# A change to a kernel

A Trainium2 kernel in raw Bass. Each change is traced through the code before it is run; then its result is given, and at the end why.

## The inputs

The reference program's inputs, by name, type and shape:

~~~text
L0_attn_x: float32 [16, 256, 256]
L0_attn_W_in: float32 [9248, 256]
L0_attn_conv_w: float32 [512, 1, 4]
L0_attn_conv_b: float32 [512]
L0_attn_A_log: float32 [32]
L0_attn_D_param: float32 [512]
L0_attn_dt_bias: float32 [32]
L0_attn_W_out: float32 [256, 512]
L0_ffn_gate_w: float32 [8, 256]
L0_ffn_w_up: float32 [704, 256]
L0_ffn_w_gate: float32 [704, 256]
L0_ffn_w_down: float32 [256, 704]
L0_ffn_up_A: float32 [8, 16, 256]
L0_ffn_up_B: float32 [8, 704, 16]
L0_ffn_gate_A: float32 [8, 16, 256]
L0_ffn_gate_B: float32 [8, 704, 16]
L0_ffn_down_A: float32 [8, 16, 704]
L0_ffn_down_B: float32 [8, 256, 16]
~~~

## The kernel

This version passes the check below. Parts that the changes do not touch are left out, as marked.

~~~python
import math
from contextlib import ExitStack
import concourse.bass as bass
from concourse import mybir
F32 = mybir.dt.float32
F32R = mybir.dt.float32r
ACT = mybir.ActivationFunctionType
ALU = mybir.AluOpType
AX_X = mybir.AxisListType.X
P = 128
SEQS, SEQ, DM = 16, 256, 256
TOK = SEQS * SEQ
TILES = TOK // P
KT = DM // P
H, HD, N = 32, 16, 128
DI = H * HD
CT = DI // P
TAPS = 4
GH = 4
GROUPS = H // GH
GCH = GH * HD
CPS = SEQ // P
BLK = 512
NBLK = TOK // BLK
TPB = BLK // P
E, R = 8, 16
# ... lines 27 to 32 left out
def f32(ap):
    return ap.bitcast(F32)
class Scope:
    over = []
    def __init__(self, nc, ctx, stage):
        self.nc, self.ctx, self.stage = nc, ctx, stage
    def sb(self, name, shape, dt=F32):
        return self.ctx.enter_context(self.nc.sbuf_tensor(f"{self.stage}_{name}", shape, dt))
    def bank(self, name):
        return self.ctx.enter_context(self.nc.psum_tensor(f"{self.stage}_{name}", [P, 512], F32))
    def sem(self, name):
        made = self.nc.alloc_semaphore(f"{self.stage}_{name}")
        self.over.append(made)
        return made
def three_passes(pe, out, wh, wl, xh, xl, start, stop, skip=False):
    pe.matmul(out, wh, xh, start=start, stop=False, skip_group_check=skip)
    pe.matmul(out, wh, xl, start=False, stop=False, skip_group_check=skip)
    return pe.matmul(out, wl, xh, start=False, stop=stop, skip_group_check=skip)
def at_least(eng, sem, value):
    if not isinstance(value, int) or value > 0:
        eng.wait_ge(sem, value)
# ... lines 54 to 68 left out
def stage_load_and_moments(nc, d, keep):
    with ExitStack() as ctx:
        sc = Scope(nc, ctx, "ln1")
        x_sb, mean, rstd = keep["x"], keep["mean"], keep["rstd"]
        st = sc.sb("st", [P, TILES, 6])
        al = slice(None)
        weights = Weights(sc, "w", [("val", keep["wv_h"], keep["wv_l"],
                                     [((al, al, slice(0, DI)), d["w_val"]),
                                      ((al, al, slice(DI, DI + 2 * H)), d["w_dt"])])])
        x_in = [sc.sem(f"x_in{c}") for c in range(8)]
# ... lines 79 to 104 left out
def stage_values(nc, d, keep):
    with ExitStack() as ctx:
        sc = Scope(nc, ctx, "val")
        x_sb, mean, rstd, xh, xl, dt_raw = (keep[n] for n in ("x", "mean", "rstd", "xh", "xl", "dt"))
        w_h, w_l = keep["wv_h"], keep["wv_l"]
# ... lines 110 to 121 left out
        small_in, pad_ready = sc.sem("small_in"), sc.sem("pad_ready")
# ... lines 123 to 143 left out
        def live(n):
            return not isinstance(n, int) or 0 <= n < SEQS
# ... lines 146 to 185 left out
        def _(pe):
            pe.wait_ge(small_in, 64)
            def slot(s, k):
# ... lines 189 to 197 left out
                if live(n):
                    pe.wait_ge(xlo_done, n + 1)
                    cols = bass.ds(n * SEQ, SEQ)
# ... lines 201 to 225 left out
        def _(act):
            act.wait_ge(pad_ready, 2)
            act.wait_ge(small_in, 64)
            def slot(s, k):
# ... lines 230 to 235 left out
                if live(n):
# ... lines 237 to 240 left out
                    for b in range(2):
# ... lines 242 to 244 left out
                        for ct in (2 * b, 2 * b + 1):
                            last = act.activation(acc[j][:, ct, :], ps_v[b][:, (ct % 2) * SEQ:(ct % 2 + 1) * SEQ],
                                                  ACT.Identity, bias=conv_b[:, ct:ct + 1],
                                                  scale=taps[:, ct, TAPS - 1:TAPS])
# ... lines 249 to 259 left out
                if live(m - 1):
                    o, kk = m - 1, 1 - k
# ... lines 262 to 266 left out
        def _(v):
# ... lines 268 to 274 left out
            def slot(s, k):
                n = s - 1
                if starts(s):
                    v.wait_ge(xhi_done, s + 1)
                    cols = bass.ds(s * SEQ, SEQ)
# ... lines 280 to 293 left out
                if live(s - 3):
                    o, kk = s - 3, 1 - k
# ... lines 296 to 301 left out
def stage_decay(nc, d, keep):
    with ExitStack() as ctx:
        sc = Scope(nc, ctx, "dec")
        dt, cumT = keep["dt"], keep["cumT"]
        az, ex, cum, carry = (sc.sb(n, [2 * H, TOK // 2]) for n in ("az", "ex", "cum", "carry"))
        a_log, na, ident = sc.sb("a_log", [2 * H, 1]), sc.sb("na", [2 * H, 1]), sc.sb("ident", [2 * H, 2 * H])
        ps = [sc.bank(f"ps{b}") for b in range(2)]
        small_in, ones, carry_ready, a_exp, na_done = (
            sc.sem(n) for n in ("small_in", "ones", "carry_ready", "a_exp", "na_done"))
        az_done, ex_done, ln_done, sp_done, ld_done, cum_done, tr_done, cumT_done, cum_out = (
            sc.sem(n) for n in ("az_done", "ex_done", "ln_done", "sp_done", "ld_done", "cum_done",
                                "tr_done", "cumT_done", "cum_out"))
        CH = 4
        W = TOK // 2 // CH
        HALF = TOK // 4 // P
        part = [slice(c * W, (c + 1) * W) for c in range(CH)]
        block = ctx.enter_context(nc.Block())
        @block.sync
        def _(sp):
            sp.dma_start(a_log[:], d["a_log"]).then_inc(small_in, 16)
            sp.dma_start(ident[:], d["ident"][0:2 * H, 0:2 * H]).then_inc(small_in, 16)
            by_parity = d["cum"].rearrange("h (s two l) -> two h s l", two=2, l=SEQ)
            pairs = W // SEQ
# ... lines 325 to 339 left out
        def _(act):
            for c in range(CH):
                act.wait_ge(az_done, c + 1)
                act.activation(ex[:, part[c]], az[:, part[c]], ACT.Exp).then_inc(ex_done, 1)
            act.wait_ge(small_in, 32)
            act.activation(na[:], a_log[:], ACT.Exp).then_inc(a_exp, 1)
            for c in range(CH):
                act.wait_ge(ex_done, c + 1)
                act.activation(ex[:, part[c]], ex[:, part[c]], ACT.Ln, bias=1.0).then_inc(ln_done, 1)
            act.wait_ge(na_done, 1)
            for c in range(CH):
                act.wait_ge(sp_done, c + 1)
                act.activation(dt[:, part[c]], dt[:, part[c]], ACT.Copy, scale=na[:, 0:1]).then_inc(ld_done, 1)
        @block.vector
        def _(v):
            for c in range(CH):
                v.scalar_tensor_tensor(az[:, part[c]], dt[:, part[c]], -1.0, dt[:, part[c]],
                                       ALU.mult, ALU.min).then_inc(az_done, 1)
            v.wait_ge(a_exp, 1)
            v.tensor_scalar(na[:], na[:], -1.0, None, ALU.mult).then_inc(na_done, 1)
            v.wait_ge(carry_ready, 1)
            for c in range(CH + 1):
                if c < CH:
                    v.wait_ge(ln_done, c + 1)
                    v.scalar_tensor_tensor(dt[:, part[c]], dt[:, part[c]], 0.0, ex[:, part[c]],
                                           ALU.max, ALU.add).then_inc(sp_done, 1)
                if c >= 1:
                    v.wait_ge(ld_done, c)
                    v.tensor_tensor_scan(cum[:, part[c - 1]], carry[:, part[c - 1]], dt[:, part[c - 1]], 0.0,
                                         ALU.mult, ALU.add).then_inc(cum_done, 1)
# ... lines 370 to 379 stand in the diff
            for b in range(2):
                for t in range(HALF):
                    col = (b * HALF + t) * P
                    if col % W == 0:
                        pe.wait_ge(cum_done, col // W + 1)
                    last = pe.transpose(ps[b][:, t * 2 * H:(t + 1) * 2 * H], cum[:, col:col + P], ident[:])
                last.then_inc(tr_done, 1)
# ... lines 387 to 497 stand in the diff
                pool.memset(f32(vp[k][:]), 0.0).then_inc(zeroed, 1)
            weights.zero(pool)
# ... lines 500 to 663 stand in the diff
        self.items = items
        self.raws = [sc.sb(f"{name}_{label}", list(hi.shape)) for label, hi, _, _ in items]
        self.loaded = [sc.sem(f"{name}_{label}_loaded") for label, _, _, _ in items]
        self.zeroed, self.hi_done, self.lo_done = (
            sc.sem(f"{name}_{n}") for n in ("zeroed", "hi_done", "lo_done"))
    def zero(self, pool):
        for raw in self.raws:
            pool.memset(raw[:], 0.0).then_inc(self.zeroed, 1)
    def load(self, sp):
        for i, (_, _, _, loads) in enumerate(self.items):
            sp.wait_ge(self.zeroed, i + 1)
            for where, src in loads:
                sp.dma_start(self.raws[i][where], src).then_inc(self.loaded[i], 16)
    def split_hi(self, act, first=0, end=None):
        for i, (_, hi, _, loads) in list(enumerate(self.items))[first:end]:
            act.wait_ge(self.loaded[i], 16 * len(loads))
            act.activation(hi[:], self.raws[i][:], ACT.Copy).then_inc(self.hi_done, 1)
    def split_lo(self, eng):
        for i, (_, hi, lo, _) in enumerate(self.items):
            eng.wait_ge(self.hi_done, i + 1)
            eng.tensor_tensor(lo[:], self.raws[i][:], f32(hi[:]), ALU.subtract).then_inc(self.lo_done, 1)
def stage_mixer_out(nc, d, keep):
    with ExitStack() as ctx:
        sc = Scope(nc, ctx, "out")
        x_sb, mean, rstd, xh, xl = (keep[n] for n in ("x", "mean", "rstd", "xh", "xl"))
        wg_h, wg_l = keep["wg_h"], keep["wg_l"]
        wo_h, wo_l = (sc.sb(n, [P, CT, DM], F32R) for n in ("wo_h", "wo_l"))
        every = (slice(None), slice(None), slice(None))
        weights = Weights(sc, "w", [("out", wo_h, wo_l, [(every, d["w_out"])])])
        st = sc.sb("st", [P, TILES, 6])
        yb = [sc.sb(f"yb{k}", [P, CT, BLK]) for k in range(2)]
        sg = [sc.sb(f"sg{ct}", [P, BLK]) for ct in range(CT)]
        u_h = [sc.sb(f"u_h{k}", [P, CT, BLK], F32R) for k in range(2)]
        u_l = [sc.sb(f"u_l{k}", [P, CT, BLK], F32R) for k in range(2)]
        ps_g = [sc.bank(f"ps_g{ct}") for ct in range(CT)]
        ps_o = [sc.bank(f"ps_o{b}") for b in range(2)]
        y_in = [sc.sem(f"y_in{k}") for k in range(2)]
        g_done, sg_done, u_done, uh_done, ul_done = (
            sc.sem(n) for n in ("g_done", "sg_done", "u_done", "uh_done", "ul_done"))
        o_done, x_done, stats_done, step, var_ready, root_done, rstd_done, x_out = (
            sc.sem(n) for n in ("o_done", "x_done", "stats_done", "step", "var_ready", "root_done",
                                "rstd_done", "x_out"))
        block = ctx.enter_context(nc.Block())
        def slots(eng, slot):
            for n in range(2):
                slot(n, n % 2)
            with eng.Fori(1, NBLK // 2) as q:
                for k in range(2):
                    slot(q * 2 + k, k)
            for n in range(NBLK, NBLK + 2):
                slot(n, n % 2)
        def live(n):
            return not isinstance(n, int) or 0 <= n < NBLK
        @block.sync
        def _(sp):
            weights.load(sp)
            y_view = d["y"].rearrange("(c f s) r l -> f r c s l", c=CT, f=2)
            def slot(n, k):
                if live(n):
                    at_least(sp, ul_done, CT * (n - 1))
                    for half in range(2):
                        rows = slice(half * GCH, (half + 1) * GCH)
                        for ct in range(CT):
                            sp.dma_start(yb[k][rows, ct, :].rearrange("p (s l) -> p s l", l=SEQ),
                                         y_view[half, :, ct, bass.ds(n * 2, 2), :]).then_inc(y_in[k], 16)
                if live(n - 2):
                    sp.wait_ge(x_done, 2 * (n - 1))
                    sp.dma_start(d["x1"][:, bass.ds((n - 2) * TPB, TPB), :],
                                 x_sb[:, bass.ds((n - 2) * TPB, TPB), :]).then_inc(x_out, 16)
            slots(sp, slot)
            sp.wait_ge(x_out, 16 * NBLK)
        @block.tensor
        def _(pe):
            def slot(n, k):
                m = n - 1
                if live(n):
                    for ct in range(CT):
                        at_least(pe, sg_done, CT * (n - 1) + ct + 1)
                        for kt in range(KT):
                            last = three_passes(pe, ps_g[ct][:], wg_h[:, kt, ct * P:(ct + 1) * P],
# ... lines 744 to 747 left out
                if live(m):
                    if isinstance(n, int) and n == 1:
                        pe.wait_ge(weights.lo_done, 1)
# ... lines 751 to 762 left out
        def _(act):
            weights.split_hi(act)
            def slot(n, k):
                if live(n):
# ... lines 767 to 770 left out
                    for ct in range(CT):
                        act.wait_ge(u_done, CT * n + ct + 1)
                        at_least(act, o_done, 2 * (n - 1))
                        act.activation(u_h[k][:, ct, :], yb[k][:, ct, :], ACT.Copy).then_inc(uh_done, 1)
            slots(act, slot)
            act.wait_ge(var_ready, 1)
            act.activation(rstd[:], rstd[:], ACT.Sqrt).then_inc(root_done, 1)
        @block.gpsimd
        def _(pool):
            weights.zero(pool)
            def slot(n, k):
                if live(n):
                    pool.wait_ge(y_in[k], 64 * (n - k) + 128)
                    for ct in range(CT):
                        pool.wait_ge(sg_done, CT * n + ct + 1)
                        pool.tensor_tensor(yb[k][:, ct, :], yb[k][:, ct, :], sg[ct][:], ALU.mult
                                           ).then_inc(u_done, 1)
            slots(pool, slot)
        @block.vector
        def _(v):
            weights.split_lo(v)
            def slot(n, k):
                m = n - 1
                if live(n):
                    for ct in range(CT):
                        v.wait_ge(uh_done, CT * n + ct + 1)
                        v.tensor_tensor(u_l[k][:, ct, :], yb[k][:, ct, :], f32(u_h[k][:, ct, :]), ALU.subtract
                                        ).then_inc(ul_done, 1)
                if live(m):
                    for b in range(2):
                        v.wait_ge(o_done, 2 * m + b + 1)
                        two = bass.ds(m * TPB + 2 * b, 2)
                        v.tensor_tensor(x_sb[:, two, :], ps_o[b][:].rearrange("p (q d) -> p q d", q=2),
                                        x_sb[:, two, :], ALU.add).then_inc(x_done, 1)
                    for q in range(TPB):
                        v.wait_ge(x_done, 2 * m + q // 2 + 1)
                        one = bass.ds(m * TPB + q, 1)
                        v.bn_stats(st[:, one, :].rearrange("p o s -> p (o s)"),
                                   x_sb[:, one, :].rearrange("p o d -> p (o d)")).then_inc(stats_done, 1)
            slots(v, slot)
            finish_moments(v, st, mean, rstd, stats_done, step, var_ready, root_done, rstd_done)
def stage_route(nc, d, keep, expert_weights):
    with ExitStack() as ctx:
        sc = Scope(nc, ctx, "rt")
        x_sb, mean, rstd = keep["x"], keep["mean"], keep["rstd"]
        wr_h, wr_l = (sc.sb(n, [P, KT, P], F32R) for n in ("wr_h", "wr_l"))
        weights = Weights(sc, "w", [("route", wr_h, wr_l, [((slice(None), slice(None), slice(0, E)), d["w_route"])])]
# ... lines 818 to 836 left out
        small_in = sc.sem("small_in")
        xn_ready, tr_done, hi_done, lo_done, l_done, lT_done, lt_done, lg_done = (
            sc.sem(n) for n in ("xn_ready", "tr_done", "hi_done", "lo_done", "l_done", "lT_done",
                                "lt_done", "lg_done"))
        x2_out = [sc.sem(f"x2_out{k}") for k in range(2)]
        step, top_done, topT_done, mx_done, soft_exp, soft_done, hotT_done, hot_copied, out = (
            sc.sem(n) for n in ("step", "top_done", "topT_done", "mx_done", "soft_exp", "soft_done",
                                "hotT_done", "hot_copied", "out"))
        block = ctx.enter_context(nc.Block())
        def slots(eng, slot, side=None):
# ... lines 847 to 859 left out
        def live(n):
            return not isinstance(n, int) or 0 <= n < NBLK
        @block.sync
        def _(sp):
            sp.dma_start(ident[:], d["ident"]).then_inc(small_in, 16)
            sp.dma_start(rank[:], d["rank"]).then_inc(small_in, 16)
# ... lines 866 to 1017 left out
        for part, place in (("h", xh), ("l", xl)):
# ... lines 1019 to 1038 left out
def stage_experts(nc, d, w):
    with ExitStack() as ctx:
        sc = Scope(nc, ctx, "ffn")
# ... lines 1042 to 1065 left out
        x2_in, msk_in, w_in, x1_in, out_done = (
# ... lines 1067 to 1080 left out
        def walk(eng, step):
            def blocks(n, k):
                for h in range(HT):
                    step(n, h, k)
            for n in range(2):
                blocks(n, n % 2)
            with eng.Fori(1, NBLK // 2 - 1) as q:
                for k in range(2):
                    blocks(q * 2 + k, k)
            for n in range(NBLK - 2, NBLK + 1):
                blocks(n, n % 2)
        def live(n, end):
            return not isinstance(n, int) or 0 <= n < end
        @block.sync
        def _(sp):
            def load(n, k):
                cols = bass.ds(n * BLK, BLK)
                at_least(sp, ug0_done, HT * (n - 1))
                for dst, src in ((x2h, "x2h"), (x2l, "x2l")):
                    sp.dma_start(f32(dst[k][:]), d[src][bass.ds(n, 1)].rearrange("n p k l -> p (n k) l")
                                 ).then_inc(x2_in[k], 16)
                at_least(sp, zp_done, 2 * (n - 1))
                for r in range(2):
                    sp.dma_start(msk[k][:, r, :], d["hot"][r * E:(r + 1) * E, cols].unsqueeze(1)
                                 .broadcast_to([E, R, BLK])).then_inc(msk_in[k], 16)
                at_least(sp, chf_done, 2 * HT * (n - 1))
                sp.dma_start(wbc[k][:], d["soft"][:, cols].partition_broadcast(P)).then_inc(w_in[k], 16)
            def store(n, k):
                for b in range(2):
                    sp.wait_ge(fin_evac, 2 * n + b + 1)
                    sp.dma_start(d["out"][bass.ds(n * 2 + b, 1)].rearrange("s (c p) d -> p (s c) d", p=P),
                                 xo[k][:, 2 * b:2 * b + 2, :]).then_inc(out_done[k], 16)
# ... lines 1113 to 1133 left out
        def _(pe):
# ... lines 1135 to 1155 left out
            def step(n, h, k):
# ... lines 1157 to 1177 left out
                if live(c - 1, STEPS):
                    hh = (h - 1) % HT
                    nn, kk = (n, k) if h >= 1 else (n - 1, 1 - k)
# ... lines 1181 to 1239 left out
        def _(pool):
# ... lines 1241 to 1245 left out
            def step(n, h, k):
# ... lines 1247 to 1252 left out
                if live(c - 1, STEPS):
                    j = (h - 1) % 2
                    kk = k if h >= 1 else 1 - k
# ... lines 1256 to 1269 left out
        def _(v):
            def masked_ax(n, k, parts):
                for a in parts:
                    b = a % 2
                    mask = msk[k][:, 0, :] if a < 2 else mdif[:]
# ... lines 1275 to 1282 left out
            def step(n, h, k):
# ... lines 1284 to 1290 left out
                if h == 2 and live(n - 1, NBLK):
                    m, kk = n - 1, 1 - k
# ... lines 1293 to 1297 left out
                if h == 4 and live(n - 1, NBLK):
                    m, kk = n - 1, 1 - k
                    v.wait_ge(x1_in[kk], 8 * (m - kk) + 16)
                    for b in range(2):
                        v.wait_ge(fin_done, 2 * m + b + 1)
                        two = xo[kk][:, 2 * b:2 * b + 2, :]
# ... lines 1304 to 1311 left out
                if h == 3 and live(n - 1, NBLK):
                    v.wait_ge(zh_done, n)
                    v.tensor_tensor(z_l[:], z_f[0][:], f32(z_h[:]), ALU.subtract).then_inc(zl_done, 1)
# ... lines 1315 to 1319 left out
                if live(c, STEPS):
                    v.wait_ge(s0_done, c + 1)
                    v.tensor_tensor(ch_f[0][j][:], ps_g[j][:], ch_f[0][j][:], ALU.mult).then_inc(p0_done, 1)
                if live(c - 1, STEPS):
                    v.wait_ge(s1_done, c)
                    v.tensor_tensor(ch_f[1][1 - j][:], ps_g[1 - j][:], ch_f[1][1 - j][:], ALU.mult
                                    ).then_inc(p1_done, 1)
            v.wait_ge(msk_in[0], 32)
            masked_ax(0, 0, (0, 1))
            walk(v, step)
def program(nc, d):
    before = len(Scope.over)
    with ExitStack() as whole:
        sm = Scope(nc, whole, "m")
# ... lines 1334 to 1345 stand in the diff
                    for n in ("wv_h", "wv_l"):
                        keep[n] = se.sb(n, [P, KT, DI + P], F32R)
                    stage_load_and_moments(nc, d, keep)
                    stage_values(nc, d, keep)
                    stage_decay(nc, d, keep)
                nc.clear_and_free_semaphores(Scope.over[before:])
                nc.all_engine_barrier()
# ... lines 1353 to 1359 stand in the diff
def kernel(**inputs):
    import numpy as np
    import concourse.bacc as bacc
    from concourse.bass_utils import run_bass_kernel_spmd
    a = {n[3:]: np.asarray(v) for n, v in inputs.items()}
    w = a["attn_W_in"]
    bc = w[2 * DI:2 * DI + 2 * H * N].reshape(2, H, N, KT, P)
    def by_k(m):
        return np.ascontiguousarray(m.T.reshape(-1, P, m.shape[0]).transpose(1, 0, 2))
    arrays = {
        "x": a["attn_x"],
        "w_val": by_k(w[:DI]),
# ... lines 1372 to 1406 left out
~~~

## The check

Each version is built for the chip and then run in the instruction-level simulator with its race detector on. The run must end, and the outputs must be finite and agree with the reference within bounds. A version can fail by a data race, a semaphore race, a deadlock, NaN or inf, wrong values, a read of memory that it has not written, or a refusal by the build. The simulator fills memory that was never written with NaN and refuses most reads of bytes that still belong to an earlier tile.

## Change 1, to the kernel above

~~~diff
--- before.py
+++ after.py
@@ -370,10 +370,10 @@
             for b in range(2):
                 v.wait_ge(tr_done, b + 1)
                 for c in range(CPS):
-                    v.tensor_copy(cumT[:, b * 16:(b + 1) * 16, :].rearrange(
-                                      "p (s two c) h -> p s two c h", two=2, c=CPS)[:, :, :, c, :],
-                                  ps[b][:].rearrange("p (s c two h) -> p s c two h", c=CPS, two=2, h=H)[:, :, c, :, :]
-                                  ).then_inc(cumT_done, 1)
+                    v.tensor_scalar(cumT[:, b * 16:(b + 1) * 16, :].rearrange(
+                                        "p (s two c) h -> p s two c h", two=2, c=CPS)[:, :, :, c, :],
+                                    ps[b][:].rearrange("p (s c two h) -> p s c two h", c=CPS, two=2, h=H)[:, :, c, :, :],
+                                    -1.0, None, ALU.mult).then_inc(cumT_done, 1)
         @block.tensor
         def _(pe):
             pe.wait_ge(small_in, 32)
@@ -387,111 +387,87 @@
 def stage_mixer(nc, d, keep):
     with ExitStack() as ctx:
         sc = Scope(nc, ctx, "mix")
-        xh, xl, cumT = (keep[n] for n in ("xh", "xl", "cumT"))
+        xh, xl, ncumT = (keep[n] for n in ("xh", "xl", "cumT"))
         mask = sc.sb("mask", [P, P])
         weights = Weights(sc, "gate", [("w", keep["wg_h"], keep["wg_l"],
                                         [((slice(None), slice(None), slice(None)), d["w_gate"])])])
         w_raw = [sc.sb(f"w_raw{j}", [P, KT, 2 * N]) for j in range(GH)]
         w_h = [sc.sb(f"w_h{j}", [P, KT, 2 * N], F32R) for j in range(GH)]
         w_l = [sc.sb(f"w_l{j}", [P, KT, 2 * N], F32R) for j in range(GH)]
-        cum = [sc.sb(f"cum{k}", [P, GH, SEQ]) for k in range(2)]
-        vst = [sc.sb(f"vst{k}", [P, CPS, GCH]) for k in range(2)]
-        vp = [sc.sb(f"vp{k}", [P, CPS, GH, 2, GCH], F32R) for k in range(2)]
+        cum = [sc.sb(f"cum{k}", [P, GH, BLK]) for k in range(3)]
+        vst = [sc.sb(f"vst{k}", [P, TPB, GCH]) for k in range(2)]
+        vp = [sc.sb(f"vp{k}", [P, TPB, GH, 2, GCH], F32R) for k in range(2)]
         d_param = sc.sb("d_param", [GCH, GROUPS])
-        vT = [sc.sb(f"vT{k}", [GCH, SEQ]) for k in range(2)]
-        dv = [sc.sb(f"dv{k}", [GCH, SEQ]) for k in range(2)]
-        y_lo = sc.sb("y_lo", [GCH, SEQ])
+        vT = [sc.sb(f"vT{k}", [GCH, BLK]) for k in range(2)]
+        yst = [sc.sb(f"yst{k}", [GCH, BLK]) for k in range(2)]
         LW = SEQ + P
-        dec = [sc.sb(f"dec{k}", [P, GH, LW]) for k in range(2)]
-        hl = [sc.sb(f"hl{k}", [P, P]) for k in range(2)]
-        bc = [sc.sb(f"bc{k}", [P, 2, 2 * SEQ], F32R) for k in range(2)]
-        m_f = [sc.sb(f"m_f{k}", [P, LW]) for k in range(2)]
-        m_h = [sc.sb(f"m_h{k}", [P, LW], F32R) for k in range(4)]
-        m_l = [sc.sb(f"m_l{k}", [P, LW], F32R) for k in range(4)]
-        yst = [sc.sb(f"yst{k}", [GCH, SEQ]) for k in range(2)]
-        ps_p = [sc.bank(f"ps_p{k}") for k in range(4)]
-        ps_c = [sc.bank(f"ps_c{k}") for k in range(2)]
+        dec = [sc.sb(f"dec{k}", [P, 2, LW]) for k in range(3)]
+        bc = [sc.sb(f"bc{k}", [P, 2, 2, BLK], F32R) for k in range(2)]
+        m_h = [sc.sb(f"m_h{k}", [P, 2, LW], F32R) for k in range(2)]
+        m_l = [sc.sb(f"m_l{k}", [P, 2, LW], F32R) for k in range(2)]
+        ps_p = [ctx.enter_context(nc.psum_tensor(f"mix_ps_p{k}", [P, 2, BLK], F32)) for k in range(2)]
+        ps_c = ctx.enter_context(nc.psum_tensor("mix_ps_c", [P, 2, BLK], F32))
         ps_y = [sc.bank(f"ps_y{k}") for k in range(2)]
         small_in, zeroed = sc.sem("small_in"), sc.sem("zeroed")
+        w_in = [sc.sem(f"w_in{j}") for j in range(GH)]
+        cum_in = [sc.sem(f"cum_in{k}") for k in range(3)]
+        v_in = [sc.sem(f"v_in{k}") for k in range(2)]
         vT_in = [sc.sem(f"vT_in{k}") for k in range(2)]
-        dv_done, ylo_done, yhi_done = sc.sem("dv_done"), sc.sem("ylo_done"), sc.sem("yhi_done")
-        w_in = [sc.sem(f"w_in{j}") for j in range(GH)]
-        cum_in = [sc.sem(f"cum_in{k}") for k in range(2)]
-        v_in = [sc.sem(f"v_in{k}") for k in range(2)]
         y_out = [sc.sem(f"y_out{k}") for k in range(2)]
-        w_hi, w_lo, hl_done, own_done = (sc.sem(n) for n in ("w_hi", "w_lo", "hl_done", "own_done"))
-        dif_done, msk_done, vh_done, vp_done = (
-            sc.sem(n) for n in ("dif_done", "msk_done", "vh_done", "vp_done"))
-        p_done, bh_done, bl_done, c_done, exp_done = (
-            sc.sem(n) for n in ("p_done", "bh_done", "bl_done", "c_done", "exp_done"))
-        mt_done, mh_done, ml_done, pv_done, y_evac = (
-            sc.sem(n) for n in ("mt_done", "mh_done", "ml_done", "pv_done", "y_evac"))
-        ITERS = GROUPS * SEQS
+        w_hi, w_lo = sc.sem("w_hi"), sc.sem("w_lo")
+        dif_done, msk_done, exp_done, vh_done, vp_done = (
+            sc.sem(n) for n in ("dif_done", "msk_done", "exp_done", "vh_done", "vp_done"))
+        p_done, bh_done, bl_done, c_done = (sc.sem(n) for n in ("p_done", "bh_done", "bl_done", "c_done"))
+        mt_done, mh_done, ml_done, pv_done, yl_done, y_evac = (
+            sc.sem(n) for n in ("mt_done", "mh_done", "ml_done", "pv_done", "yl_done", "y_evac"))
+        ITERS = GROUPS * NBLK
         UNITS = GH * ITERS
         block = ctx.enter_context(nc.Block())
-        def walk(eng, iteration, after_first=None, last=None):
-            pairs = SEQS // 2 - (1 if last else 0)
-            def end_of_group(g):
-                if last:
-                    s = SEQS - 2
-                    iteration(g * SEQS + s, g, s, 0)
-                    last(g * SEQS + s + 1, g, s + 1, 1)
-            for i in range(4):
-                if after_first and i == 2:
-                    after_first(0)
-                iteration(i, 0, i, i % 2)
-            with eng.Fori(2, pairs) as q:
-                for k in range(2):
-                    iteration(q * 2 + k, 0, q * 2 + k, k)
-            end_of_group(0)
-            with eng.Fori(1, GROUPS) as g:
-                if after_first:
-                    for k in range(2):
-                        iteration(g * SEQS + k, g, k, k)
-                    after_first(g)
-                with eng.Fori(1 if after_first else 0, pairs) as q:
-                    for k in range(2):
-                        s = q * 2 + k
-                        iteration(g * SEQS + s, g, s, k)
-                end_of_group(g)
-            for i in range(ITERS, ITERS + 4):
-                iteration(i, GROUPS - 1, i, i % 2)
-        def live(n, end):
-            return not isinstance(n, int) or 0 <= n < end
+        def place(t):
+            i = t // GH
+            return i, i // NBLK, i % NBLK, t % GH
         @block.sync
         def _(sp):
             def load_weights(g):
                 for j in range(GH):
-                    at_least(sp, w_lo, g * GH + j - GH + 1)
-                    sp.dma_start(w_raw[j][:], d["w_bc"][bass.ds((g % GROUPS) * GH + j, 1)].rearrange("h p k n -> p (h k) n")
-                                 ).then_inc(w_in[j], 16)
-            def iteration(i, g, s, k):
-                if live(i, ITERS):
-                    at_least(sp, msk_done, i - 1)
-                    sp.dma_start(cum[k][:], d["cum"][bass.ds(g * GH, GH), bass.ds(s * SEQ, SEQ)]
-                                 .partition_broadcast(P)).then_inc(cum_in[k], 16)
-                    at_least(sp, vp_done, i - 1)
-                    sp.dma_start(vst[k][:], d["val"][bass.ds(s, 1), :, :, bass.ds(g * GCH, GCH)]
-                                 .rearrange("s p c q -> p (s c) q")).then_inc(v_in[k], 16)
-                    at_least(sp, dv_done, i - 1)
-                    sp.dma_start(vT[k][:], d["vT"][bass.ds(g * GCH, GCH), bass.ds(s * SEQ, SEQ)]
-                                 ).then_inc(vT_in[k], 16)
-                if live(i - 3, ITERS):
-                    sp.wait_ge(y_evac, i - 2)
-                    sp.dma_start(d["y"][bass.ds(i - 3, 1)].rearrange("i c l -> (i c) l"), yst[1 - k][:]
-                                 ).then_inc(y_out[1 - k], 16)
-            def next_weights(g):
-                load_weights(g + 1)
-                if isinstance(g, int):
-                    weights.load(sp)
+                    at_least(sp, w_lo, (g - 1) * GH + j + 1)
+                    sp.dma_start(w_raw[j][:], d["w_bc"][g * GH + j]).then_inc(w_in[j], 16)
+            def load(i):
+                g, q, k = i // NBLK, i % NBLK, i % 2
+                at_least(sp, dif_done, GH * (i - 2))
+                sp.dma_start(cum[i % 3][:], d["cum"][g * GH:(g + 1) * GH, q * BLK:(q + 1) * BLK]
+                             .partition_broadcast(P)).then_inc(cum_in[i % 3], 16)
+                at_least(sp, vp_done, i - 1)
+                for s in range(2):
+                    sp.dma_start(vst[k][:, CPS * s:CPS * (s + 1), :],
+                                 d["val"][2 * q + s, :, :, g * GCH:(g + 1) * GCH]).then_inc(v_in[k], 16)
+            def load_vT(i):
+                g, q, k = i // NBLK, i % NBLK, i % 2
+                at_least(sp, yl_done, i - 1)
+                sp.dma_start(vT[k][:], d["vT"][g * GCH:(g + 1) * GCH, q * BLK:(q + 1) * BLK]
+                             ).then_inc(vT_in[k], 16)
+            def store(i):
+                g, q, k = i // NBLK, i % NBLK, i % 2
+                first = g * SEQS + 2 * q
+                sp.wait_ge(y_evac, i + 1)
+                sp.dma_start(d["y"][first:first + 2].rearrange("s c l -> c s l"),
+                             yst[k][:].rearrange("c (s l) -> c s l", s=2)).then_inc(y_out[k], 16)
             load_weights(0)
             sp.dma_start(mask[:], d["mask"]).then_inc(small_in, 16)
             sp.dma_start(d_param[:], d["d_param"]).then_inc(small_in, 16)
-            walk(sp, iteration, next_weights)
+            for i in range(ITERS + 3):
+                if i < ITERS:
+                    load(i)
+                if 1 <= i <= ITERS:
+                    load_vT(i - 1)
+                if i % NBLK == 2 and i // NBLK + 1 < GROUPS:
+                    load_weights(i // NBLK + 1)
+                if i == NBLK:
+                    weights.load(sp)
+                if i >= 3:
+                    store(i - 3)
             for k in range(2):
                 sp.wait_ge(y_out[k], 16 * (ITERS // 2))
-            for j in range(GH):
-                sp.wait_ge(w_in[j], 16 * (GROUPS + 1))
         @block.gpsimd
         def _(pool):
             for k in range(2):
@@ -500,164 +476,152 @@
             pool.wait_ge(zeroed, 2)
             pool.wait_ge(small_in, 32)
             def diag(k, part):
-                return bass.AP(vp[k], part * GCH, [[CPS * GH * P, P], [GH * P, CPS], [P + HD, GH], [1, HD]])
-            def iteration(i, g, s, k):
-                if live(i, ITERS):
-                    pool.wait_ge(cum_in[k], 8 * (i - k) + 16)
-                    at_least(pool, mt_done, GH * (i - 1))
+                return bass.AP(vp[k], part * GCH, [[TPB * GH * P, P], [GH * P, TPB], [P + HD, GH], [1, HD]])
+            for t in range(UNITS):
+                i, g, q, j = place(t)
+                k = i % 2
+                if j == 0:
+                    pool.wait_ge(cum_in[i % 3], 16 * (i // 3 + 1))
+                at_least(pool, mt_done, t - 2)
+                for s in range(2):
                     for c in range(CPS):
-                        row = cumT[:, bass.ds(s * CPS + c, 1), bass.ds(g * GH, GH)].rearrange("p o h -> p (o h)")
-                        w = SEQ if c == 0 else P
-                        pool.tensor_tensor(dec[k][:, :, c * SEQ:c * SEQ + w], cum[k][:, :, c * P:c * P + w],
-                                           row.unsqueeze(2).broadcast_to([P, GH, w]), ALU.subtract
-                                           ).then_inc(dif_done, 1)
-                    pool.wait_ge(dif_done, 2 * i + 2)
-                    pool.wait_ge(v_in[k], 8 * (i - k) + 16)
+                        tile = (2 * q + s) * CPS + c
+                        w = SEQ - c * P
+                        last = pool.tensor_scalar(
+                            dec[t % 3][:, s, c * SEQ:c * SEQ + w], cum[i % 3][:, j, s * SEQ + c * P:(s + 1) * SEQ],
+                            ncumT[:, tile, g * GH + j:g * GH + j + 1], 1.0, ALU.add, ALU.mult)
+                last.then_inc(dif_done, 1)
+                pool.wait_ge(dif_done, t + 1)
+                tri = dec[t % 3][:].rearrange("p s (b l) -> p s b l", l=P)[:, :, 0:3:2, :]
+                pool.tensor_tensor(tri, tri, mask[:].unsqueeze(1).unsqueeze(1).broadcast_to([P, 2, 2, P]),
+                                   ALU.add).then_inc(msk_done, 1)
+                if j == 0:
+                    pool.wait_ge(v_in[k], 32 * (i // 2 + 1))
                     at_least(pool, pv_done, GH * (i - 1))
-                    tri = dec[k][:].rearrange("p h (b l) -> p h b l", l=P)[:, :, 0:3:2, :]
-                    pool.tensor_tensor(tri, tri, mask[:].unsqueeze(1).unsqueeze(1).broadcast_to([P, GH, 2, P]),
-                                       ALU.add).then_inc(msk_done, 1)
                     v4 = vst[k][:].rearrange("p c (h q) -> p c h q", q=HD)
                     pool.tensor_copy(diag(k, 0), v4).then_inc(vh_done, 1)
                     pool.wait_ge(vh_done, i + 1)
                     pool.tensor_tensor(diag(k, 1), v4, diag(k, 0).bitcast(F32), ALU.subtract
                                        ).then_inc(vp_done, 1)
-            walk(pool, iteration)
         @block.tensor
         def _(pe):
             pe.wait_ge(zeroed, 2)
-            def iteration(i, g, s, k):
-                cols = None
-                for j in range(GH):
-                    t = i * GH + j
-                    if live(i, ITERS):
-                        pe.wait_ge(w_lo, g * GH + j + 1)
-                        at_least(pe, bl_done, t - 3)
-                        cols = bass.ds(s * SEQ, SEQ)
-                        for b in range(2):
-                            for kt in range(KT):
-                                last = three_passes(
-                                    pe, ps_p[j][:, b * SEQ:(b + 1) * SEQ],
-                                    w_h[j][:, kt, b * N:(b + 1) * N], w_l[j][:, kt, b * N:(b + 1) * N],
-                                    xh[:, kt, cols], xl[:, kt, cols], kt == 0, kt == KT - 1)
-                        last.then_inc(p_done, 1)
-                    if live(t - 2, UNITS):
-                        pe.wait_ge(bl_done, t - 1)
-                        at_least(pe, mt_done, t - 3)
-                        hi, lo = bc[j % 2][:, 0, :], bc[j % 2][:, 1, :]
-                        three_passes(pe, ps_c[j % 2][:, 0:SEQ], hi[:, 0:P], lo[:, 0:P],
-                                     hi[:, SEQ:], lo[:, SEQ:], True, True)
-                        pe.matmul(ps_c[j % 2][:, SEQ:], hi[:, P:SEQ], bc[j % 2][:, :, SEQ + P:],
-                                  start=True, stop=False, skip_group_check=True)
-                        pe.matmul(ps_c[j % 2][:, SEQ:LW], lo[:, P:SEQ], hi[:, SEQ + P:],
-                                  start=False, stop=True, skip_group_check=True).then_inc(c_done, 1)
-                    if live(t - 4, UNITS):
-                        n, o = i - 1, 1 - k
-                        if j == 0:
-                            pe.wait_ge(vp_done, n + 1)
-                            at_least(pe, y_evac, n - 1)
-                        pe.wait_ge(ml_done, t - 3)
-                        for c in range(CPS):
-                            seen = slice(c * P, SEQ)
-                            mine = slice(c * SEQ, c * SEQ + SEQ - c * P)
-                            pe.matmul(ps_y[o][:, seen], vp[o][:, c, j, :, :].rearrange("p h q -> p (h q)"),
-                                      m_h[j][:, mine], start=(j == 0 and c == 0), stop=False,
-                                      skip_group_check=True)
-                            last = pe.matmul(ps_y[o][0:GCH, seen], vp[o][:, c, j, 0, :], m_l[j][:, mine],
-                                             start=False, stop=(j == GH - 1 and c == CPS - 1),
-                                             skip_group_check=True)
-                        last.then_inc(pv_done, 1)
-            walk(pe, iteration)
+            def project(t):
+                i, g, q, j = place(t)
+                if q == 0:
+                    pe.wait_ge(w_lo, g * GH + j + 1)
+                cols = slice(q * BLK, (q + 1) * BLK)
+                for b in range(2):
+                    for kt in range(KT):
+                        last = three_passes(pe, ps_p[t % 2][:, b, :], w_h[j][:, kt, b * N:(b + 1) * N],
+                                            w_l[j][:, kt, b * N:(b + 1) * N], xh[:, kt, cols], xl[:, kt, cols],
+                                            kt == 0, kt == KT - 1)
+                last.then_inc(p_done, 1)
+            def scores(t):
+                pe.wait_ge(bl_done, t + 1)
+                at_least(pe, ml_done, t)
+                for s in range(2):
+                    for c in range(CPS):
+                        own = slice(s * SEQ + c * P, s * SEQ + (c + 1) * P)
+                        seen = slice(s * SEQ + c * P, (s + 1) * SEQ)
+                        hi, lo = bc[t % 2][:, 0, :, :], bc[t % 2][:, 1, :, :]
+                        last = three_passes(pe, ps_c[:, s, c * SEQ:c * SEQ + SEQ - c * P], hi[:, 0, own], lo[:, 0, own],
+                                            hi[:, 1, seen], lo[:, 1, seen], True, True)
+                last.then_inc(c_done, 1)
+            def values(t):
+                i, g, q, j = place(t)
+                o = i % 2
+                if j == 0:
+                    pe.wait_ge(vp_done, i + 1)
+                    at_least(pe, y_evac, i - 1)
+                for s in range(2):
+                    for c in range(CPS):
+                        seen = slice(s * SEQ + c * P, (s + 1) * SEQ)
+                        mine = slice(c * SEQ, c * SEQ + SEQ - c * P)
+                        pe.matmul(ps_y[o][:, seen], vp[o][:, s * CPS + c, j, :, :].rearrange("p h q -> p (h q)"),
+                                  m_h[t % 2][:, s, mine], start=(j == 0 and s == 0 and c == 0), stop=False,
+                                  skip_group_check=True)
+                        last = pe.matmul(ps_y[o][0:GCH, seen], vp[o][:, s * CPS + c, j, 0, :], m_l[t % 2][:, s, mine],
+                                         start=False, stop=(j == GH - 1 and s == 1 and c == CPS - 1),
+                                         skip_group_check=True)
+                last.then_inc(pv_done, 1)
+            for t in range(UNITS + 3):
+                if t < UNITS:
+                    project(t)
+                if t == UNITS + 1:
+                    pe.wait_ge(ml_done, UNITS - 1)
+                if t == UNITS + 2:
+                    pe.wait_ge(ml_done, UNITS)
+                if t >= 3:
+                    values(t - 3)
+                if 1 <= t <= UNITS:
+                    scores(t - 1)
         @block.scalar
         def _(act):
             act.wait_ge(small_in, 32)
             def split_weights(g, j):
                 act.wait_ge(w_in[j], g * 16 + 16)
                 act.activation(w_h[j][:], w_raw[j][:], ACT.Copy).then_inc(w_hi, 1)
-            def last(i, g, s, k):
-                iteration(i, g, s, k, True)
-            def iteration(i, g, s, k, last=False):
-                if live(i - 2, ITERS):
-                    act.wait_ge(pv_done, GH * (i - 1))
-                    at_least(act, y_evac, i - 2)
-                    act.activation(y_lo[:], ps_y[k][GCH:, 0:SEQ], ACT.Copy).then_inc(ylo_done, 1)
-                for j in range(GH):
-                    t = i * GH + j
-                    if live(t - 3, UNITS):
-                        r = (j + 1) % 4
-                        act.wait_ge(mt_done, t - 2)
-                        at_least(act, pv_done, t - 6)
-                        act.activation(m_h[r][:], m_f[(j + 1) % 2][:], ACT.Copy).then_inc(mh_done, 1)
-                    if live(t - 2, UNITS):
-                        act.wait_ge(c_done, t - 1)
-                        at_least(act, own_done, t - 3)
-                        act.activation(hl[j % 2][:], ps_c[j % 2][:, LW:], ACT.Copy).then_inc(hl_done, 1)
-                    if live(i, ITERS):
-                        act.wait_ge(p_done, t + 1)
-                        at_least(act, c_done, t - 1)
-                        if j == 3:
-                            act.wait_ge(vT_in[k], 8 * (i - k) + 16)
-                            at_least(act, yhi_done, i - 1)
-                        act.activation(bc[j % 2][:, 0, :], ps_p[j][:], ACT.Copy).then_inc(bh_done, 1)
-                        if j < 2:
-                            act.wait_ge(msk_done, i + 1)
-                            half = dec[k][:, 2 * j:2 * j + 2, :]
-                            act.activation(half, half, ACT.Exp).then_inc(exp_done, 1)
-                        if last:
-                            split_weights(g + 1, j)
-                        if j == 3:
-                            act.activation(dv[k][:], vT[k][:], ACT.Copy, scale=d_param[:, bass.ds(g, 1)]
-                                           ).then_inc(dv_done, 1)
             for j in range(GH):
                 split_weights(0, j)
-            walk(act, iteration, last=last)
+            for t in range(UNITS + 1):
+                if t < UNITS:
+                    i, g, q, j = place(t)
+                    act.wait_ge(p_done, t + 1)
+                    at_least(act, c_done, t - 1)
+                    act.activation(bc[t % 2][:, 0, :, :], ps_p[t % 2][:], ACT.Copy).then_inc(bh_done, 1)
+                    act.wait_ge(msk_done, t + 1)
+                    act.activation(dec[t % 3][:], dec[t % 3][:], ACT.Exp).then_inc(exp_done, 1)
+                    if q == NBLK - 1 and g + 1 < GROUPS:
+                        split_weights(g + 1, j)
+                if t >= 1:
+                    act.wait_ge(mt_done, t)
+                    at_least(act, pv_done, t - 2)
+                    act.activation(m_h[(t - 1) % 2][:], ps_c[:, :, 0:LW], ACT.Copy).then_inc(mh_done, 1)
             weights.split_hi(act)
         @block.vector
         def _(v):
             def split_weights(g, j):
                 v.wait_ge(w_hi, g * GH + j + 1)
                 v.tensor_tensor(w_l[j][:], w_raw[j][:], f32(w_h[j][:]), ALU.subtract).then_inc(w_lo, 1)
-            def last(i, g, s, k):
-                iteration(i, g, s, k, True)
-            def iteration(i, g, s, k, last=False):
-                for j in range(GH):
-                    t = i * GH + j
-                    if j == 1 and live(i - 2, ITERS):
-                        v.wait_ge(pv_done, GH * (i - 1))
-                        v.wait_ge(dv_done, i - 1)
-                        at_least(v, y_out[k], 8 * (i - k) - 16)
-                        v.tensor_tensor(yst[k][:], ps_y[k][0:GCH, 0:SEQ], dv[k][:], ALU.add).then_inc(yhi_done, 1)
-                    if j == 2 and live(i - 2, ITERS):
-                        v.wait_ge(ylo_done, i - 1)
-                        v.wait_ge(yhi_done, i - 1)
-                        v.tensor_tensor(yst[k][:], yst[k][:], y_lo[:], ALU.add).then_inc(y_evac, 1)
-                    if live(t - 3, UNITS):
-                        r = (j + 1) % 4
-                        v.wait_ge(mh_done, t - 2)
-                        at_least(v, pv_done, t - 6)
-                        v.tensor_tensor(m_l[r][:], m_f[(j + 1) % 2][:], f32(m_h[r][:]), ALU.subtract
-                                        ).then_inc(ml_done, 1)
-                    if live(t - 2, UNITS):
-                        r = (j + 2) % 4
-                        kk = k if j >= 2 else 1 - k
-                        n = i if j >= 2 else i - 1
-                        v.wait_ge(c_done, t - 1)
-                        v.wait_ge(hl_done, t - 1)
-                        own = ps_c[j % 2][:, SEQ:LW]
-                        v.tensor_tensor(own, own, hl[j % 2][:], ALU.add).then_inc(own_done, 1)
-                        v.wait_ge(own_done, t - 1)
-                        v.wait_ge(exp_done, n * 2 + r // 2 + 1)
-                        v.tensor_tensor(m_f[j % 2][:], ps_c[j % 2][:, 0:LW], dec[kk][:, r, :], ALU.mult
-                                        ).then_inc(mt_done, 1)
-                    if live(i, ITERS):
-                        v.wait_ge(bh_done, t + 1)
-                        v.tensor_tensor(bc[j % 2][:, 1, :], ps_p[j][:], f32(bc[j % 2][:, 0, :]), ALU.subtract
-                                        ).then_inc(bl_done, 1)
-                        if last:
-                            split_weights(g + 1, j)
+            def evacuate(i):
+                g, k = i // NBLK, i % 2
+                v.wait_ge(pv_done, GH * (i + 1))
+                v.wait_ge(vT_in[k], 16 * (i // 2 + 1))
+                at_least(v, y_out[k], 16 * (i // 2))
+                v.scalar_tensor_tensor(yst[k][:], vT[k][:], d_param[:, g:g + 1], ps_y[k][GCH:, :], ALU.mult, ALU.add
+                                       ).then_inc(yl_done, 1)
+            def evacuate_high(i):
+                k = i % 2
+                v.wait_ge(yl_done, i + 1)
+                v.tensor_tensor(yst[k][:], ps_y[k][0:GCH, :], yst[k][:], ALU.add).then_inc(y_evac, 1)
+            v.wait_ge(small_in, 32)
             for j in range(GH):
                 split_weights(0, j)
-            walk(v, iteration, last=last)
+            for t in range(UNITS + 1):
+                if t >= 1:
+                    v.wait_ge(c_done, t)
+                    v.wait_ge(exp_done, t)
+                    v.tensor_tensor(ps_c[:, :, 0:LW], ps_c[:, :, 0:LW], dec[(t - 1) % 3][:], ALU.mult
+                                    ).then_inc(mt_done, 1)
+                if t < UNITS:
+                    i, g, q, j = place(t)
+                    v.wait_ge(bh_done, t + 1)
+                    v.tensor_tensor(bc[t % 2][:, 1, :, :], ps_p[t % 2][:], f32(bc[t % 2][:, 0, :, :]), ALU.subtract
+                                    ).then_inc(bl_done, 1)
+                    if q == NBLK - 1 and g + 1 < GROUPS:
+                        split_weights(g + 1, j)
+                if t >= 1:
+                    v.wait_ge(mh_done, t)
+                    at_least(v, pv_done, t - 2)
+                    v.tensor_tensor(m_l[(t - 1) % 2][:], ps_c[:, :, 0:LW], f32(m_h[(t - 1) % 2][:]), ALU.subtract
+                                    ).then_inc(ml_done, 1)
+                if t % GH == 3 and t >= 2 * GH - 1:
+                    evacuate(t // GH - 1)
+                if t % GH == 0 and t >= 2 * GH:
+                    evacuate_high(t // GH - 2)
+            evacuate(ITERS - 1)
+            evacuate_high(ITERS - 1)
             weights.split_lo(v)
 class Weights:
     def __init__(self, sc, name, items):
@@ -1334,12 +1298,12 @@
         keep = {"xh": sm.sb("xh", [P, KT, TOK], F32R), "xl": sm.sb("xl", [P, KT, TOK], F32R)}
         with ExitStack() as ctx:
             sc = Scope(nc, ctx, "k")
-            keep.update(x=sc.sb("x", [P, TILES, DM]), mean=sc.sb("mean", [P, TILES]),
-                        rstd=sc.sb("rstd", [P, TILES]))
+            keep.update(mean=sc.sb("mean", [P, TILES]), rstd=sc.sb("rstd", [P, TILES]))
             with ExitStack() as mix:
                 keep["cumT"] = Scope(nc, mix, "c").sb("cumT", [P, TILES, H])
                 with ExitStack() as early:
                     se = Scope(nc, early, "e")
+                    keep["x"] = se.sb("x", [P, TILES, DM])
                     keep["dt"] = se.sb("dt", [2 * H, TOK // 2])
                     keep["vs"] = [se.sb(f"vs{k}", [P, CT, SEQ]) for k in range(2)]
                     keep["vtok"] = [se.sb(f"vtok{k}", [P, CPS, DI]) for k in range(2)]
@@ -1353,7 +1317,8 @@
                 for n in ("wg_h", "wg_l"):
                     keep[n] = Scope(nc, mix, "g").sb(n, [P, KT, DI], F32R)
                 stage_mixer(nc, d, keep)
-                stage_mixer_out(nc, d, keep)
+            keep["x"] = sc.sb("x1", [P, TILES, DM])
+            stage_mixer_out(nc, d, keep)
             w, items = expert_weights(keep["xh"], keep["xl"], d)
             stage_route(nc, d, keep, items)
         stage_experts(nc, d, w)
~~~

### Trace

1. Hunks in order.
   - `stage_decay`: the evacuation into `cumT` becomes `tensor_scalar` by -1.0, still counted on `cumT_done`.
   - `stage_mixer`: rebuilt around 512-column blocks. `cum` and `dec` have three slots; `ps_p` is 2 tensors of two banks, `ps_c` is one of two banks, `ps_y` is 2 banks; the loops are unrolled, SP's over `ITERS` and the other engines' over `UNITS`.
   - Its queues: new waits on `dif_done`, `mt_done`, `ml_done`, `yl_done` and `y_evac`. `dv`, `y_lo`, `hl` and `m_f` are removed.
   - `program`: `x` moves into the `early` scope. `keep["x"]` is rebound to a new `x1`, and `stage_mixer_out` moves outside the `mix` scope.

2. Decay. The source is PSUM and the output is fp32 SBUF on VectorE, with an immediate scalar; shapes match the former copy. The mixer reads it as `ncumT` in `tensor_scalar(... ALU.add, ALU.mult)` with 1.0, giving cum + (-cumT), the former difference. It closes.

3. Space. The mixer holds `xh`, `xl` 64 KiB, `cumT` 4, gate weights 8, raw gate 4, `w_*` 24, `cum` 24, `vst` 2, `vp` 16, `vT` and `yst` 8, `dec` 9, `bc` 16, `m_h` and `m_l` 12, plus about 1: near 192 KiB, against about 208 usable. PSUM is 4 + 2 + 2 = 8 banks. Each matmul output stays in one bank (`ps_p[..][:, b, :]` is 512 fp32; `ps_c[:, s, ...]` ends at column 384). It fits.

4. Does `project(t)` overwrite `ps_p[t % 2]` too soon? It has no wait of its own for the slot. At t=2, PE has already run `scores(0)` in trip 1, which waits `bl_done` 1; that subtraction is the last reader of `ps_p[0]`. At t=50, trip 49 ran `scores(48)`, waiting for 49. The slot is free each time.

5. `ps_c` is single. `scores(t)` does `at_least(pe, ml_done, t)`, so unit t-1's subtraction, its last reader, is done. VectorE multiplies in place after `c_done`, ScalarE copies after `mt_done`, and VectorE subtracts after `mh_done`: the three never share the bank at once. In each bank the c=0 group finishes before the c=1 group's `start=True`; the Trainium skill's PSUM page says such a start clears bits, not data, so c=0 sums remain.

6. `ps_y`: only j=0, s=0, c=0 starts. Columns 256:512 find clear bits and overwrite, and `m_l` products then add. The write of block i waits `y_evac` i-1, so block i-2 in the same bank has been evacuated. It closes.

7. `values(t-3)` reads `m_h` and `m_l` of unit t-3. At t=3, PE passed `scores(1)` in trip 2 with `ml_done` 1, so unit 0 is ready. The tail has explicit waits: t=UNITS+1 needs UNITS-1 and t=UNITS+2 needs UNITS. Writers of unit t-1 wait `pv_done` t-2, which covers unit t-3 in the same slot. It closes.

8. Pool and loads. `dec[t % 3]` is rewritten after `mt_done` t-2, which covers unit t-3. `cum[i % 3]` is reloaded after `dif_done` 4(i-2), which covers block i-3. `vst` waits `vp_done` i-1, `vT` waits `yl_done` i-1, and `yst` waits `y_out` 16*(i//2). The counts per slot are 16*(i//3+1) for `cum` and 32*(i//2+1) for the two `vst` DMAs. The mask op waits `dif_done` t+1 before reading `dec`. These agree.

9. Is there a cycle? Block 0 is evacuated at VectorE t=7, needing `pv_done` 4, produced by `values(3)` in PE trip 6, which needs results only through unit 4. Its `vT` comes in SP step 1. `evacuate_high(0)` comes at t=8, and PE's first need of it is `values(8)` in trip 11. SP step 3 stores block 0 after `load(3)`, which needs only `dif_done` 4 and `vp_done` 2, reached at unit 4, with block 1 already loaded. The last pair, `evacuate(31)` and `evacuate_high(31)`, follows the loop. No cycle appears.

10. Weights for g+1 load at i % 8 == 2 after `w_lo`. ScalarE rewrites `w_h[j]` after `p_done` of the same j in the last block, and `w_l` follows through `w_hi`. PE at q == 0 waits `w_lo` g*4+j+1. It closes.

11. New name `x1`: who writes it before its first read? Before, `x` was allocated beside `mean`, filled in `stage_load_and_moments`, and lived through `stage_mixer_out`. Now that tensor is `se.sb("x", ...)`, released when `early` ends, and the mixer's tensors are allocated after that. Then `keep["x"] = sc.sb("x1", [P, TILES, DM])` takes a fresh tensor, and no line of that hunk fills it.

12. Inside `stage_mixer_out`, the SP queue runs `weights.load(sp)`, loads `yb` from `d["y"]`, and stores `x_sb` to `d["x1"]`; it loads nothing into `x_sb`. The printed VectorE body first touches it in m=0, b=0: `v.tensor_tensor(x_sb[:, two, :], ps_o[b]..., x_sb[:, two, :], ALU.add)`, with tiles 0 and 1 as an input. No printed write of `x1` precedes that read. The left-out lines of this stage lie in the PE and ScalarE parts and are unchanged; they were written when `x_sb` arrived filled.

13. What lies there? With `mix` closed, the 32 KiB of `x1` can take the space of `cumT`, `wg_h`, `wg_l` and mixer buffers. The residual add therefore reads bytes of earlier tiles, or bytes never written.

14. A second fault: `wg_h` and `wg_l` were allocated in `mix`, yet the moved stage still reads `wg_h[:, kt, ct * P:(ct + 1) * P]` after that scope ended. New tensors may cover them, and `x1` written for later blocks could change the gate weights. This is another lifetime error.

15. Ranking. The mixer rewrite closes on the printed lines. The read of `x1` in the first block of the output stage has no writer on any schedule, and the released gate weights are read in the same stage. The forecast is a refused read of unwritten or stale bytes, ahead of wrong residuals or a later overlap race.

Verdict before the run: it reads memory that it has not written, or goes out of bounds (chance of passing: 4 in 100).

### Result

The version read memory that it had not written, or went out of bounds.

~~~text
RuntimeError: Attempt to read data for sbuf tensor k_x1 (id: 76) accessed memory that's potentially conflicting with
  - c_cumT (line 40, 
~~~

## Trying a fix

Steps 11 to 13 found the fault the message reports: `k_x1` (id 76) is read with no writer, over bytes of `c_cumT`; line 40 belongs to `c_cumT`, and the text is cut there. Step 14's released `wg_h` and `wg_l` are mended too.

~~~diff
--- before.py
+++ after.py
@@ -312,4 +312,5 @@
             sc.sem(n) for n in ("az_done", "ex_done", "ln_done", "sp_done", "ld_done", "cum_done",
                                 "tr_done", "cumT_done", "cum_out"))
+        x_saved = sc.sem("x_saved")
         CH = 4
         W = TOK // 2 // CH
@@ -321,4 +322,5 @@
             sp.dma_start(a_log[:], d["a_log"]).then_inc(small_in, 16)
             sp.dma_start(ident[:], d["ident"][0:2 * H, 0:2 * H]).then_inc(small_in, 16)
+            sp.dma_start(d["x1"][:, 0:TILES, :], keep["x"][:, 0:TILES, :]).then_inc(x_saved, 16)
             by_parity = d["cum"].rearrange("h (s two l) -> two h s l", two=2, l=SEQ)
             pairs = W // SEQ
@@ -351,4 +353,5 @@
                 act.wait_ge(sp_done, c + 1)
                 act.activation(dt[:, part[c]], dt[:, part[c]], ACT.Copy, scale=na[:, 0:1]).then_inc(ld_done, 1)
+            act.wait_ge(x_saved, 16)
         @block.vector
         def _(v):
@@ -390,6 +393,4 @@
         xh, xl, ncumT = (keep[n] for n in ("xh", "xl", "cumT"))
         mask = sc.sb("mask", [P, P])
-        weights = Weights(sc, "gate", [("w", keep["wg_h"], keep["wg_l"],
-                                        [((slice(None), slice(None), slice(None)), d["w_gate"])])])
         w_raw = [sc.sb(f"w_raw{j}", [P, KT, 2 * N]) for j in range(GH)]
         w_h = [sc.sb(f"w_h{j}", [P, KT, 2 * N], F32R) for j in range(GH)]
@@ -463,6 +464,4 @@
                 if i % NBLK == 2 and i // NBLK + 1 < GROUPS:
                     load_weights(i // NBLK + 1)
-                if i == NBLK:
-                    weights.load(sp)
                 if i >= 3:
                     store(i - 3)
@@ -473,5 +472,4 @@
             for k in range(2):
                 pool.memset(f32(vp[k][:]), 0.0).then_inc(zeroed, 1)
-            weights.zero(pool)
             pool.wait_ge(zeroed, 2)
             pool.wait_ge(small_in, 32)
@@ -579,5 +577,4 @@
                     at_least(act, pv_done, t - 2)
                     act.activation(m_h[(t - 1) % 2][:], ps_c[:, :, 0:LW], ACT.Copy).then_inc(mh_done, 1)
-            weights.split_hi(act)
         @block.vector
         def _(v):
@@ -623,5 +620,4 @@
             evacuate(ITERS - 1)
             evacuate_high(ITERS - 1)
-            weights.split_lo(v)
 class Weights:
     def __init__(self, sc, name, items):
@@ -651,8 +647,9 @@
         sc = Scope(nc, ctx, "out")
         x_sb, mean, rstd, xh, xl = (keep[n] for n in ("x", "mean", "rstd", "xh", "xl"))
-        wg_h, wg_l = keep["wg_h"], keep["wg_l"]
+        wg_h, wg_l = (sc.sb(n, [P, KT, DI], F32R) for n in ("wg_h", "wg_l"))
         wo_h, wo_l = (sc.sb(n, [P, CT, DM], F32R) for n in ("wo_h", "wo_l"))
         every = (slice(None), slice(None), slice(None))
-        weights = Weights(sc, "w", [("out", wo_h, wo_l, [(every, d["w_out"])])])
+        weights = Weights(sc, "w", [("gate", wg_h, wg_l, [(every, d["w_gate"])]),
+                                    ("out", wo_h, wo_l, [(every, d["w_out"])])])
         st = sc.sb("st", [P, TILES, 6])
         yb = [sc.sb(f"yb{k}", [P, CT, BLK]) for k in range(2)]
@@ -662,4 +659,5 @@
         ps_g = [sc.bank(f"ps_g{ct}") for ct in range(CT)]
         ps_o = [sc.bank(f"ps_o{b}") for b in range(2)]
+        x_in = sc.sem("x_in")
         y_in = [sc.sem(f"y_in{k}") for k in range(2)]
         g_done, sg_done, u_done, uh_done, ul_done = (
@@ -682,4 +680,5 @@
         def _(sp):
             weights.load(sp)
+            sp.dma_start(x_sb[:, 0:TILES, :], d["x1"][:, 0:TILES, :]).then_inc(x_in, 16)
             y_view = d["y"].rearrange("(c f s) r l -> f r c s l", c=CT, f=2)
             def slot(n, k):
@@ -699,4 +698,5 @@
         @block.tensor
         def _(pe):
+            pe.wait_ge(weights.lo_done, 2)
             def slot(n, k):
                 m = n - 1
@@ -754,4 +754,5 @@
         def _(v):
             weights.split_lo(v)
+            v.wait_ge(x_in, 16)
             def slot(n, k):
                 m = n - 1
@@ -1315,6 +1316,4 @@
                 nc.clear_and_free_semaphores(Scope.over[before:])
                 nc.all_engine_barrier()
-                for n in ("wg_h", "wg_l"):
-                    keep[n] = Scope(nc, mix, "g").sb(n, [P, KT, DI], F32R)
                 stage_mixer(nc, d, keep)
             keep["x"] = sc.sb("x1", [P, TILES, DM])
~~~

`x` is saved to `d["x1"]` before its scope ends and reloaded into `x1`; VectorE waits for `x_in` 16 before the residual add. The gate weights now live in the output stage, and TensorE waits for `lo_done` 2, both weight sets, before its first matmul. That stage needs about 177 KiB, so it fits. The risks are left-out uses of the gate tensors and a second fault that the stopped run did not reach. Chance of passing: 77 in 100.

The patched version passed the check.

The run confirms the whole patch in the simulator; it was not run on a chip. It cures both lifetime faults, though neither mend was tested alone. It gives up loading and splitting the gate weights during the mixer, and adds a store of `x` and a reload into `x1`. `lo_done` 2 also makes the gate matmuls wait for the output weights, more order than they need; the printed wait for 1 at `n == 1` now holds nothing.

## Why change 1 failed

Whatever a stage takes as loaded must be written in the tensor that now bears the name, and must stay allocated until its last read. The refusal of reads over an earlier tile's bytes is the check's rule; the missing writer shows in the printed code. Before the change `x` lay beside `mean` in the outer scope, and the stage ran inside `mix`, where the gate weights were still allocated. By the code a chip would add leftover bytes in place of the residual and give wrong outputs.

The trace in hindsight. Steps 11 and 12 decided it: a new name, no writer, and the residual add as first reader. Step 13 placed it rightly among earlier tiles' bytes.

Step 9 is false in "The last pair, `evacuate(31)` and `evacuate_high(31)`": `ITERS = GROUPS * NBLK` is 8*8 = 64, so the last pair is 63. The absence of a cycle does not turn on it.

Step 12 left PE and ScalarE lines aside; the result agrees with it. Step 14's second fault is a real lifetime error by the printed scopes, but no run showed it alone; the patched version does not have it, as `stage_mixer_out` allocates and fills its own gate weights. The passing run found no fault in the mixer rewrite, now without its gate load and splits.

To carry over. When a change shortens a tensor's scope and rebinds its key to a fresh tensor, find a write under the new name before its first read, and check that every other tensor a moved stage reads is still allocated.
